# A change to a kernel

A Trainium2 kernel in Tile for eight cores. Each change is traced through the code before it is run; then its result is given, and at the end why.

## The inputs

From the reference program:

~~~python
kernel_name = 'mk_seq_preln_d1_jaxref_r4_ac9fea'
~~~

The reference program's inputs, by name, type and shape, before any split over the cores:

~~~text
L0_attn_hidden: bfloat16 [4, 1024, 256]
L0_attn_Wq: bfloat16 [256, 256]
L0_attn_Wk: bfloat16 [256, 256]
L0_attn_Wv: bfloat16 [256, 256]
L0_attn_Wo: bfloat16 [256, 256]
L0_ffn_gate_w: bfloat16 [8, 256]
L0_ffn_lb_bias: bfloat16 [8]
L0_ffn_expert_gate_w: bfloat16 [8, 128, 256]
L0_ffn_expert_up_w: bfloat16 [8, 128, 256]
L0_ffn_expert_down_w: bfloat16 [8, 256, 128]
L0_ffn_shared_gate_w: bfloat16 [256, 256]
L0_ffn_shared_up_w: bfloat16 [256, 256]
L0_ffn_shared_down_w: bfloat16 [256, 256]
~~~

## The kernel

This version passes the check below.

~~~python
import numpy as np
import concourse.bass as bass
import concourse.tile as tile
from concourse import mybir
from concourse.libnrt import (
    PhysicalAddress,
    get_dma_mask_from_physical,
    logical_to_physical_core_id,
)
BF = mybir.dt.bfloat16
F32 = mybir.dt.float32
F16 = mybir.dt.float16
F32R = mybir.dt.float32r
ACT = mybir.ActivationFunctionType
ALU = mybir.AluOpType
AX = mybir.AxisListType
GROUPS = [list(range(8))]
EPS = 1e-5
BIG = 1.0e30
SHIFT = 9.0
def input_shard_spec():
    r8 = ("core_a", "core_b", "hbm")
    return {
        "L0_ffn_expert_gate_w": (r8, None, None),
        "L0_ffn_expert_up_w": (r8, None, None),
        "L0_ffn_expert_down_w": (r8, None, None),
        "L0_ffn_shared_gate_w": (r8, None),
        "L0_ffn_shared_up_w": (r8, None),
        "L0_ffn_shared_down_w": (r8, None),
    }
def _consts():
    p = np.arange(128)[:, None]
    q = np.arange(64)[None, :]
    own = (p >= 64) & (p - 64 <= q)
    win = own | ((p < 64) & (p > q))
    par = ((np.arange(128) // 16) % 2)[:, None]
    full = np.concatenate([np.eye(128), np.ones((128, 128)), 1.0 - par, par], 1)
    bias = lambda ok: np.where(ok, -4.0 * SHIFT, -BIG)
    first = np.stack([np.concatenate([bias(own), bias(win)], 1), np.concatenate([bias(win)] * 2, 1)])
    addend = np.concatenate([np.eye(128), bias(win), bias(win)], 1)
    n = np.arange(128) + 1
    cap = np.full((2, 128, 4), 2.0 ** 14)
    cap[0, :, 0] = np.where(n == 1, 2.0 ** 23, np.where(n < 4, 2.0 ** 17, np.where(n < 64, 2.0 ** 15, 2.0 ** 14)))
    k = np.arange(192)[None, :]
    wide = np.where((k > p) & (k <= p + 64), 0.0, -BIG)
    return full.astype(np.float16), first, addend, (1.0 / cap).reshape(256, 4).astype(np.float32), wide
def kernel(tc, ins, outs):
    import ml_dtypes
    nc = tc.nc
    out = outs[0][:, :, :].flatten_outer_dims()
    x_d = ins["L0_attn_hidden"][:, :, :].flatten_outer_dims()
    full, first, addend, cap, wide = _consts()
    NCON = full.shape[1]
    i_d = nc.inline_tensor(addend.astype(ml_dtypes.bfloat16), name="itab")
    c_d = nc.inline_tensor(full, name="ctab")
    f_d = nc.inline_tensor(first.reshape(256, 128).astype(ml_dtypes.bfloat16), name="ftab")
    h_d = nc.inline_tensor(cap, name="captab")
    w_d = nc.inline_tensor(wide.astype(ml_dtypes.bfloat16), name="widetab")
    from contextlib import ExitStack
    es = ExitStack()
    with es:
        sb = es.enter_context(tc.sbuf_pool(name="sb", bufs=1))
        wk2 = es.enter_context(tc.sbuf_pool(name="wk2", bufs=2))
        main = es.enter_context(ExitStack())
        ps = main.enter_context(tc.psum_pool(name="ps", bufs=1))
        def bank(tag, shape, dt, name):
            return ps.tile(shape, dt, tag=tag, bufs={"s": 4, "n": 2, "tp": 1, "y": 1}[tag], name=name)
        PE, AC, DV = mybir.EngineType.PE, mybir.EngineType.Activation, mybir.EngineType.DVE
        main.enter_context(tc.manual_schedule(engines={PE, AC, DV}))
        sp_pid = nc.sync.partition_id()
        half = nc.sync.snap(sp_pid % 2)
        xt = sb.tile([128, 5, 256], BF, name="xt")
        con = sb.tile([128, NCON], F16, name="con")
        cb = sb.tile([128, 256], BF, name="cb")
        m0 = sb.tile([128, 128], BF, name="m0")
        wraw = sb.tile([128, 4, 2, 256], BF, name="wraw")
        eg = sb.tile([128, 256], BF, name="eg")
        eu = sb.tile([128, 256], BF, name="eu")
        ed = sb.tile([128, 2, 128], BF, name="ed")
        s4 = sb.tile([32, 3, 256], BF, name="s4")
        gw = sb.tile([8, 256], BF, name="gw")
        lb = sb.tile([128, 8], BF, name="lb")
        cap_t = sb.tile([128, 4], F32, name="cap_t")
        zz = sb.tile([128, 512], BF, name="zz")
        nc.vector.memset(zz[:], 0.0)
        nc.gpsimd.memset(xt[0:64, 0, :], 0.0)
        def load_w(eng, i, n):
            eng.dma_start(out=wraw[:, i, :, :], in_=ins[n][:, :].rearrange("(m p) d -> p m d", p=128))
        nc.sync.dma_start(
            out=xt[:, 1:5, :],
            in_=x_d[bass.ds(sp_pid * 512, 512), :].rearrange("(t p) d -> p t d", p=128),
        )
        nc.sync.dma_start(out=xt[64:128, 0, :], in_=x_d[bass.ds(sp_pid // 2 * 1024 + half * 448, 64), :])
        nc.scalar.dma_start(out=cb[:], in_=i_d[:, :])
        load_w(nc.scalar, 1, "L0_attn_Wk")
        load_w(nc.scalar, 0, "L0_attn_Wq")
        nc.gpsimd.dma_start(out=con[:], in_=c_d[:, :])
        load_w(nc.gpsimd, 2, "L0_attn_Wv")
        nc.gpsimd.dma_start(out=eg[:], in_=ins["L0_ffn_expert_gate_w"][0])
        nc.gpsimd.dma_start(out=eu[:], in_=ins["L0_ffn_expert_up_w"][0])
        nc.gpsimd.dma_start(
            out=ed[:], in_=ins["L0_ffn_expert_down_w"][0].rearrange("(m p) i -> p m i", p=128)
        )
        for i, n in enumerate(["L0_ffn_shared_gate_w", "L0_ffn_shared_up_w", "L0_ffn_shared_down_w"]):
            nc.sync.dma_start(out=s4[:, i, :], in_=ins[n][:, :])
        nc.sync.dma_start(out=m0[:], in_=f_d[bass.ds(half * 128, 128), :])
        nc.sync.dma_start(out=gw[:], in_=ins["L0_ffn_gate_w"][:, :])
        load_w(nc.sync, 3, "L0_attn_Wo")
        nc.gpsimd.dma_start(out=lb[:], in_=ins["L0_ffn_lb_bias"][:].partition_broadcast(128))
        nc.sync.dma_start(out=cap_t[:], in_=h_d[bass.ds(half * 128, 128), :])
        idb = cb[:, 0:128]
        idh = con[:, 0:128]
        ones = con[:, 128:256]
        epsT = sb.tile([128, 1], F32, name="epsT")
        nc.vector.memset(epsT[:], EPS)
        nc.scalar.preload_act_table_set("natural_log_exp_and_others")
        eo = sb.tile([128, 2], F32, name="eo")
        VW = sb.tile([128, 8, 16, 17], F16, name="VW")
        def warm(n):
            pz = bank("y", [128, 512], F32, "pz")
            for w in range(n):
                nc.tensor.matmul(pz[:], zz[:, 0:128], zz[:], start=(w == 0), stop=(w == n - 1))
        st1 = sb.tile([128, 5, 6], F32, name="st1")
        mv1 = sb.tile([128, 5, 2], F32, name="mv1")
        ln1 = sb.tile([128, 5], F32, name="ln1")
        rs1 = sb.tile([128, 5], F32, name="rs1")
        nm1 = sb.tile([128, 5], F32, name="nm1")
        xh = sb.tile([128, 5, 256], F16, name="xh")
        xT = sb.tile([128, 2, 512], BF, name="xT")
        wT = sb.tile([128, 4, 2, 256], BF, name="wT")
        pay = sb.tile([128, 960], BF, name="pay")
        allw = sb.tile([128, 8, 960], BF, name="allw")
        def turn_w(i, tag="s"):
            pt = bank(tag, [128, 2, 256], BF, "pt")
            for m in range(2):
                for k in range(2):
                    nc.tensor.transpose(
                        pt[:, k, m * 128:(m + 1) * 128], wraw[:, i, m, k * 128:(k + 1) * 128], idb
                    )
            return pt
        onerow = sb.tile([1, 128], F32, name="onerow")
        nc.vector.memset(onerow[:], 1.0)
        warm(8)
        for s in (1, 2, 3, 4, 0):
            nc.vector.bn_stats(st1[:, s, :], xt[:, s, :])
        for s in (1, 2, 3, 4, 0):
            nc.vector.bn_aggr(mv1[:, s, :], st1[:, s, :])
        for i in (1, 0, 2):
            pt = turn_w(i)
            nc.scalar.copy(wT[:, i, :, :], pt[:])
        px = bank("tp", [128, 2, 512], BF, "px")
        for k in range(2):
            for s in range(4):
                nc.tensor.transpose(px[:, k, s * 128:(s + 1) * 128], xt[:, s + 1, k * 128:(k + 1) * 128], idb)
        nc.vector.tensor_copy(xT[:], px[:])
        warm(2)
        nc.scalar.activation(ln1[:], mv1[:, :, 1], ACT.Ln, bias=epsT[:])
        nc.scalar.activation(rs1[:], ln1[:], ACT.Exp, scale=-0.5)
        nc.vector.scalar_tensor_tensor(nm1[:], mv1[:, :, 0], -1.0, rs1[:], ALU.mult, ALU.mult)
        for s in (1, 2, 0):
            nc.vector.tensor_scalar(
                xh[:, s, :], xt[:, s, :], mv1[:, s, 0:1], rs1[:, s:s + 1], ALU.subtract, ALU.mult
            )
        for s in (3, 4):
            nc.scalar.activation(
                xh[:, s, :], xt[:, s, :], ACT.Identity, bias=nm1[:, s:s + 1], scale=rs1[:, s:s + 1]
            )
        def share_weights():
            pp = bank("tp", [128, 960], BF, "pp")
            for k in range(2):
                nc.tensor.transpose(pp[:, k * 128:(k + 1) * 128], eg[:, k * 128:(k + 1) * 128], idb)
                nc.tensor.transpose(pp[:, 256 + k * 128:256 + (k + 1) * 128], eu[:, k * 128:(k + 1) * 128], idb)
                nc.tensor.transpose(pp[:, 512 + k * 128:512 + (k + 1) * 128], ed[:, k, :], idb)
            for k in range(2):
                for i in range(3):
                    nc.tensor.transpose(
                        pp[:, 768 + i * 64 + k * 32:768 + i * 64 + (k + 1) * 32],
                        s4[:, i, k * 128:(k + 1) * 128],
                        idb[0:32, 0:32],
                    )
            return pp
        def send_weights(pp):
            nc.vector.tensor_copy(pay[:], pp[:])
            with tc.collective(replica_groups=GROUPS, shared_outs=[allw[:]], sems=1) as cc:
                (wsem,) = cc.sems
                inc = cc.remote_dma_broadcast_einops(
                    allw[:], pay[:], remote_sem=wsem, repeat="R p f -> S p R f"
                )
                cc.wait_inc(wsem, inc, acquire=[allw[:]])
            shw = sb.tile([128, 4, 8, 32], BF, name="shw")
            nc.gpsimd.tensor_copy(
                shw[:].rearrange("p i r s -> p r i s"),
                allw[:, :, 768:896].rearrange("p r (i s) -> p r i s", i=4),
            )
            return shw
        pp = share_weights()
        xhT = sb.tile([128, 2, 640], F16, name="xhT")
        pxa = bank("n", [128, 2, 384], F16, "pxa")
        pxb = bank("n", [128, 2, 256], F16, "pxb")
        for s in (1, 2, 0, 3, 4):
            for k in range(2):
                dst = pxa[:, k, s * 128:(s + 1) * 128] if s < 3 else pxb[:, k, (s - 3) * 128:(s - 2) * 128]
                nc.tensor.transpose(dst, xh[:, s, k * 128:(k + 1) * 128], idh)
        pto = turn_w(3)
        nc.vector.tensor_copy(xhT[:, :, 64:384], pxa[:, :, 64:384])
        nc.scalar.copy(xhT[:, :, 384:640], pxb[:])
        nc.vector.tensor_copy(eo[:], con[:, 256:258])
        nc.vector.tensor_copy(wT[:, 3, :, :], pto[:])
        KT = [sb.tile([128, 2, 320], F32R, name="KT%d" % g) for g in range(2)]
        QT = [sb.tile([128, 2, 2, 4, 64], F32R, name="QT%d" % g) for g in range(2)]
        def project_qk(dst, i, lo, n):
            for t in range(2):
                for k in range(2):
                    nc.tensor.matmul(
                        dst[:, t, :], wT[:, i, k, t * 128:(t + 1) * 128], xhT[:, k, lo:lo + n],
                        start=(k == 0), stop=(k == 1),
                    )
        def split_q(eng, g, o, pq):
            src, dst = pq[:].rearrange("p t (b q) -> p t b q", b=4), QT[g][:, :, o, :, :]
            if eng is nc.scalar:
                eng.activation(dst, src, ACT.Copy, scale=eo[:, o:o + 1])
            else:
                eng.tensor_scalar(dst, src, eo[:, o:o + 1], None, ALU.mult)
        pq = bank("s", [128, 2, 256], F32, "pq")
        pkh = bank("y", [128, 2, 64], F32, "pkh")
        pk = bank("s", [128, 2, 256], F32, "pk")
        project_qk(pq, 0, 128, 256)
        project_qk(pkh, 1, 64, 64)
        project_qk(pk, 1, 128, 256)
        split_q(nc.scalar, 0, 0, pq)
        nc.vector.tensor_copy(KT[0][:, :, 0:64], pkh[:])
        split_q(nc.vector, 0, 1, pq)
        shw = send_weights(pp)
        nc.scalar.copy(KT[0][:, :, 64:320], pk[:])
        nc.vector.tensor_copy(KT[1][:, :, 0:64], KT[0][:, :, 256:320])
        def values(c, vec):
            pv = bank("n", [128, 2, 256], F32, "pv")
            for b in range(2):
                w = 2 * c + b
                for k in range(2):
                    nc.tensor.matmul(
                        pv[:, b, :], xhT[:, k, 64 + w * 64:192 + w * 64], wT[:, 2, k, :],
                        start=(k == 0), stop=(k == 1),
                    )
            pv4 = pv[:].rearrange("p b (h d) -> p (b h) d", h=16)
            vw = VW[:, 2 * c:2 * c + 2, :, 0:16].rearrange("p b h d -> p (b h) d")
            if vec:
                nc.vector.tensor_copy(vw, pv4)
            else:
                nc.scalar.copy(vw, pv4)
        gwT = sb.tile([128, 2, 8], BF, name="gwT")
        gwo = sb.tile([128, 2, 8], F16, name="gwo")
        sgw = sb.tile([128, 8], F32, name="sgw")
        def router_weights():
            pg = bank("tp", [128, 2, 8], BF, "pg")
            for k in range(2):
                nc.tensor.transpose(pg[:, k, :], gw[:, k * 128:(k + 1) * 128], idb[0:8, 0:8])
            nc.vector.tensor_copy(gwT[:], pg[:])
        def router_weights_b():
            po = bank("tp", [128, 4, 8], F32, "po")
            for d in range(2):
                for k in range(2):
                    nc.tensor.matmul(
                        po[:, d, :], wraw[:, 3, k, d * 128:(d + 1) * 128], gwT[:, k, :],
                        start=(k == 0), stop=(k == 1),
                    )
            for k in range(2):
                nc.tensor.matmul(po[:, 2, :], ones, gwT[:, k, :], start=(k == 0), stop=(k == 1))
            nc.vector.tensor_copy(gwo[:], po[:, 0:2, :])
            nc.vector.tensor_copy(sgw[:], po[:, 2, :])
        x1 = sb.tile([128, 4, 256], F32, name="x1")
        x2T = sb.tile([128, 2, 512], F16, name="x2T")
        nl = sb.tile([128, 4, 8], F32, name="nl")
        en = sb.tile([128, 4, 8], F32, name="en")
        sc = sb.tile([128, 4, 8], F32, name="sc")
        m8 = sb.tile([128, 4, 8], F32, name="m8")
        rp = sb.tile([128, 4, 8], F32, name="rp")
        den = sb.tile([128, 4, 1], F32, name="den")
        cat = sb.tile([128, 4, 2, 8], F16, name="cat")
        uns = sb.tile([128, 4, 8], BF, name="uns")
        rec = sb.tile([128, 4, 16], F32, name="rec")
        mv2 = sb.tile([128, 4, 2], F32, name="mv2")
        rs2 = sb.tile([128, 4], F32, name="rs2")
        an, aT, xh2, pys = {}, {}, {}, {}
        def scores(c):
            mk = (m0[:] if c == 0 else cb[:, 128:256]).unsqueeze(1).to_broadcast([128, 4, 128])
            S = [bank("s", [128, 2, 2, 2, 64], F32, "pS") for j in range(4)]
            for pS in S:
                nc.tensor.matmul(
                    pS[:].rearrange("p o t b q -> p (o t) (b q)"), idb, mk, start=True, stop=False
                )
            for t in range(2):
                for b in range(2):
                    w = c % 2 * 2 + b
                    for j in range(4):
                        rows = slice(32 * j, 32 * j + 32)
                        nc.tensor.matmul(
                            S[j][:, :, t, b, :], KT[c // 2][rows, t, w * 64:w * 64 + 128],
                            QT[c // 2][rows, t, :, w, :],
                            start=False, stop=(t == 1 and b == 1),
                        )
            return S
        def exps(S, js):
            out = []
            for j in js:
                pm = wk2.tile([128, 2, 2, 2, 64], F16, tag="M%d" % j, bufs=4, name="pm")
                nc.scalar.activation(pm[:], S[j][:], ACT.Exp, scale=0.25)
                out.append(pm)
            return out
        def weigh(c, P):
            nd = bank("n", [128, 16, 17], F32, "nd")
            for j in range(4):
                for t in range(2):
                    for o in range(2):
                        for b in range(2):
                            h = 8 * t + 2 * j + o
                            nc.tensor.matmul(
                                nd[64 * b:64 * b + 64, h, :], P[j][:, o, t, b, :], VW[:, 2 * c + b, h, :],
                                start=True, stop=True, tile_position=(0, 64 * b),
                            )
            nc.vector.reciprocal(rec[:, c, :], nd[:, 0:16, 16])
            an[c] = wk2.tile([128, 16, 16], F16, name="an")
            nc.vector.tensor_tensor(
                an[c][:], nd[:, 0:16, 0:16], rec[:, c, :].unsqueeze(2).to_broadcast([128, 16, 16]), ALU.mult
            )
        def turn_a(c, eng):
            tp = bank("tp", [128, 2, 128], F16, "tpa")
            for k in range(2):
                nc.tensor.transpose(
                    tp[:, k, :], an[c][:].rearrange("p h d -> p (h d)")[:, k * 128:(k + 1) * 128], idh
                )
            aT[c] = wk2.tile([128, 2, 128], F16, name="aT")
            (nc.scalar.copy if eng is nc.scalar else eng.tensor_copy)(aT[c][:], tp[:])
        def project(c):
            py = bank("s" if c else "y", [128, 264], F32, "py")
            y = py[:, 0:256]
            pys[c] = y
            for k in range(2):
                nc.tensor.matmul(
                    y[:, k * 128:(k + 1) * 128], xT[:, k, c * 128:(c + 1) * 128], idb,
                    start=(k == 0), stop=False,
                )
            for t in range(2):
                nc.tensor.matmul(y, aT[c][:, t, :], wT[:, 3, t, :], start=False, stop=(t == 1))
            lg = py[:, 256:264]
            for k in range(2):
                nc.tensor.matmul(
                    lg, xT[:, k, c * 128:(c + 1) * 128], gwT[:, k, :], start=(k == 0), stop=False
                )
            for t in range(2):
                nc.tensor.matmul(lg, aT[c][:, t, :], gwo[:, t, :], start=False, stop=(t == 1))
            st2 = wk2.tile([128, 6], F32, name="st2")
            nc.vector.bn_stats(st2[:], y)
            nc.vector.bn_aggr(mv2[:, c, :], st2[:])
            nc.vector.scalar_tensor_tensor(nl[:, c, :], sgw[:], mv2[:, c, 0:1], lg, ALU.mult, ALU.subtract)
        def norm_a(c):
            ln2 = wk2.tile([128, 1], F32, name="ln2")
            nc.scalar.activation(ln2[:], mv2[:, c, 1:2], ACT.Ln, bias=epsT[:])
            nc.scalar.activation(rs2[:, c:c + 1], ln2[:], ACT.Exp, scale=-0.5)
        def norm_b(c):
            xh2[c] = wk2.tile([128, 256], F16, name="xh2")
            nc.vector.tensor_scalar(
                xh2[c][:], pys[c], mv2[:, c, 0:1], rs2[:, c:c + 1], ALU.subtract, ALU.mult
            )
            nc.vector.scalar_tensor_tensor(nl[:, c, :], nl[:, c, :], rs2[:, c:c + 1], lb[:], ALU.mult, ALU.subtract)
        def keep(c):
            nc.scalar.copy(x1[:, c, :], pys[c])
        def route():
            nc.vector.tensor_scalar_add(en[:], en[:], 1.0)
            nc.vector.reciprocal(sc[:], en[:])
            for c in range(4):
                nc.vector.max(m8[:, c, :], sc[:, c, :])
            nc.vector.scalar_tensor_tensor(den[:], m8[:, :, 0:1], 1e-8, m8[:, :, 1:2], ALU.add, ALU.add)
            nc.vector.memset(m8[:, :, 2:8], -1.0)
            for c in range(4):
                nc.vector.match_replace(rp[:, c, :], m8[:, c, :], sc[:, c, :], -2.0)
            nc.vector.reciprocal(den[:], den[:])
            nc.vector.tensor_scalar(uns[:], rp[:], -2.0, -BIG, ALU.not_equal, ALU.mult)
            nc.vector.tensor_scalar(cat[:, :, 1, :], rp[:], -2.0, None, ALU.is_equal)
            nc.vector.tensor_tensor(sc[:], sc[:], den[:].to_broadcast([128, 4, 8]), ALU.mult)
            nc.vector.tensor_tensor(cat[:, :, 0, :], sc[:], cat[:, :, 1, :], ALU.mult)
        def turn_x2(c, vec=False):
            px2 = bank("y", [128, 2, 128], F16, "px2")
            for k in range(2):
                nc.tensor.transpose(px2[:, k, :], xh2[c][:, k * 128:(k + 1) * 128], idh)
            if vec:
                nc.vector.tensor_copy(x2T[:, :, c * 128:(c + 1) * 128], px2[:])
            else:
                nc.scalar.copy(x2T[:, :, c * 128:(c + 1) * 128], px2[:])
        hT = sb.tile([128, 10, 512], BF, name="hT")
        def ffn_banks(i):
            return bank("s", [128, 512], F32, "pgt"), bank("nny"[i % 3], [128, 512], F32, "put")
        def gate_up(i, pgt, put, lo=0, hi=512, parts="gu", src=None):
            masked = i >= 2 and src is None
            src = x2T if src is None else src
            for k in range(2) if "g" in parts else ():
                wg = shw[:, k, 4 * i:4 * i + 4, :] if i < 2 else allw[:, i - 2, k * 128:(k + 1) * 128]
                nc.tensor.matmul(
                    pgt[:, lo:hi], wg, src[:, k, lo:hi], start=(k == 0), stop=(k == 1 and not masked)
                )
            for k in range(2) if "u" in parts else ():
                wu = (
                    shw[:, 2 + k, 4 * i:4 * i + 4, :] if i < 2
                    else allw[:, i - 2, 256 + k * 128:256 + (k + 1) * 128]
                )
                nc.tensor.matmul(put[:, lo:hi], wu, src[:, k, lo:hi], start=(k == 0), stop=(k == 1))
        def silu(i, pgt):
            if i >= 2:
                for c in range(4):
                    nc.tensor.matmul(
                        pgt[:, c * 128:(c + 1) * 128], uns[:, c, i - 2:i - 1].to_broadcast([128, 128]), idb,
                        start=False, stop=(c == 3),
                    )
            sg = wk2.tile([128, 512], BF, name="sg")
            nc.scalar.activation(sg[:], pgt[:], ACT.Silu)
            return sg
        def times_up(i, put, sg):
            if i < 2:
                nc.vector.tensor_tensor(hT[:, i, :], put[:], sg[:], ALU.mult)
            else:
                nc.vector.scalar_tensor_tensor(
                    hT[:, i, :], sg[:], wm[:, i - 2:i - 1], put[:], ALU.mult, ALU.mult
                )
        wm = sb.tile([128, 8], F32, name="wm")
        def stats():
            pst = bank("tp", [1, 17], F32, "pst")
            for c in range(4):
                nc.tensor.matmul(pst[:, 0:16], ones[:, 0:1], cat[:, c, :, :], start=(c == 0), stop=(c == 3))
            nc.tensor.matmul(pst[:, 16:17], ones[:, 0:1], safe[:], start=True, stop=True)
            mys = sb.tile([1, 17], F32, name="mys")
            alls = sb.tile([1, 8, 17], F32, name="alls")
            nc.vector.tensor_copy(mys[:], pst[:])
            with tc.collective(replica_groups=GROUPS, shared_outs=[alls[:]], sems=1) as cc:
                (ssem,) = cc.sems
                inc = cc.remote_dma_broadcast_einops(
                    alls[:], mys[:], remote_sem=ssem, repeat="R p f -> S p R f"
                )
                cc.wait_inc(ssem, inc, acquire=[alls[:]])
            return alls
        def mean_weights(alls):
            tot = sb.tile([1, 17], F32, name="tot")
            nc.vector.tensor_reduce(tot[:], alls[:].rearrange("p r f -> p f r"), AX.X, ALU.add)
            cnt = sb.tile([1, 8], F32, name="cnt")
            nc.vector.tensor_scalar_max(cnt[:], tot[:, 8:16], 1.0)
            nc.vector.reciprocal(cnt[:], cnt[:])
            nc.vector.tensor_tensor(cnt[:], tot[:, 0:8], cnt[:], ALU.mult)
            pw = bank("tp", [128, 8], F32, "pw")
            nc.tensor.matmul(pw[:], onerow[:], cnt[:], start=True, stop=True)
            nc.vector.tensor_copy(wm[:], pw[:])
            nc.vector.tensor_scalar(flag[:], tot[:, 16:17], 65536.0, None, ALU.not_equal)
        flag = sb.tile([1, 1], mybir.dt.int32, name="flag")
        safe = sb.tile([128, 1], F16, name="safe")
        def check_rows():
            low = sb.tile([128, 4, 16], F32, name="low")
            fit = sb.tile([128, 4, 16], F32, name="fit")
            nc.gpsimd.tensor_scalar(low[:], rec[:], 2.0 ** -23, None, ALU.is_ge)
            nc.gpsimd.tensor_tensor(fit[:], rec[:], cap_t[:].unsqueeze(2).to_broadcast([128, 4, 16]), ALU.mult)
            nc.gpsimd.tensor_scalar(fit[:], fit[:], 1.0, None, ALU.is_le)
            nc.gpsimd.tensor_tensor(fit[:], fit[:], low[:], ALU.mult)
            nc.gpsimd.tensor_tensor(low[:, 0:2, :], fit[:, 0:2, :], fit[:, 2:4, :], ALU.add)
            w = 16
            nc.gpsimd.tensor_tensor(fit[:, 0, :], low[:, 0, :], low[:, 1, :], ALU.add)
            while w > 2:
                w //= 2
                nc.gpsimd.tensor_tensor(fit[:, 0, 0:w], fit[:, 0, 0:w], fit[:, 0, w:2 * w], ALU.add)
            nc.gpsimd.tensor_tensor(safe[:], fit[:, 0, 0:1], fit[:, 0, 1:2], ALU.add)
        P = {}
        S = scores(0)
        P[0] = exps(S, range(4))
        S = scores(1)
        pq = bank("y", [128, 2, 256], F32, "pq")
        pk = bank("n", [128, 2, 256], F32, "pk")
        project_qk(pq, 0, 384, 256)
        project_qk(pk, 1, 384, 256)
        P[1] = exps(S, (0, 1))
        nc.scalar.copy(KT[1][:, :, 64:320], pk[:])
        P[1] += exps(S, (2, 3))
        nc.vector.tensor_copy(VW[:, :, :, 16], ones)
        split_q(nc.vector, 1, 0, pq)
        split_q(nc.vector, 1, 1, pq)
        values(0, True)
        S = scores(2)
        weigh(0, P[0])
        P[2] = exps(S, range(4))
        values(1, False)
        S = scores(3)
        P[3] = exps(S, range(4))
        turn_a(0, nc.vector)
        weigh(1, P[1])
        router_weights()
        values(2, False)
        router_weights_b()
        project(0)
        turn_a(1, nc.scalar)
        norm_a(0)
        weigh(2, P[2])
        norm_b(0)
        keep(0)
        values(3, False)
        project(1)
        turn_a(2, nc.scalar)
        norm_a(1)
        weigh(3, P[3])
        check_rows()
        keep(1)
        project(2)
        turn_a(3, nc.scalar)
        norm_a(2)
        norm_b(1)
        turn_x2(0)
        g0 = ffn_banks(0)
        g1 = ffn_banks(1)
        gate_up(0, *g0, 0, 128)
        project(3)
        norm_a(3)
        turn_x2(1)
        gate_up(1, *g1, 0, 128)
        gate_up(0, *g0, 128, 256)
        norm_b(2)
        norm_b(3)
        turn_x2(2)
        gate_up(1, *g1, 128, 256)
        gate_up(0, *g0, 256, 384)
        gate_up(1, *g1, 256, 384)
        turn_x2(3, True)
        nc.scalar.activation(en[:], nl[:], ACT.Exp)
        keep(2)
        keep(3)
        route()
        gate_up(0, *g0, 384, 512)
        gate_up(1, *g1, 384, 512)
        g = ffn_banks(2)
        gate_up(2, *g, parts="g")
        times_up(0, g0[1], silu(0, g0[0]))
        times_up(1, g1[1], silu(1, g1[0]))
        alls = stats()
        gate_up(2, *g, parts="u")
        g = {2: g, 3: ffn_banks(3)}
        gate_up(3, *g[3])
        for i in range(2, 10):
            if i == 6:
                unsafe = nc.values_load(flag[0:1, 0:1], min_val=0, max_val=1)
            sg = silu(i, g[i][0])
            if i < 8:
                g[i + 2] = ffn_banks(i + 2)
                gate_up(i + 2, *g[i + 2])
            if i == 2:
                mean_weights(alls)
            times_up(i, g[i][1], sg)
        ob = sb.tile([128, 4, 256], BF, name="ob")
        go = sb.tile([128, 8, 4, 256], BF, name="go")
        pd = [bank("s", [128, 256], F32, "pd") for c in range(4)]
        def down(c, i):
            rhs = allw[:, :, 896 + i * 32:896 + (i + 1) * 32] if i < 2 else allw[:, i - 2, 512:768]
            nc.tensor.matmul(
                pd[c][:], hT[:, i, c * 128:(c + 1) * 128], rhs, start=(i == 0), stop=(i == 9)
            )
        for c in (0, 1):
            for i in range(9):
                down(c, i)
        for c in range(4):
            for i in range(9 if c < 2 else 0, 10):
                down(c, i)
            nc.vector.tensor_tensor(ob[:, c, :], pd[c][:], x1[:, c, :], ALU.add)
        o4 = out.rearrange("(r c p) d -> p r c d", p=128, c=4)
        with tc.collective(replica_groups=GROUPS, shared_outs=[go[:]], sems=4) as cc:
            for arm in tc.SwitchCoreId([mybir.EngineType.Pool, mybir.EngineType.SP, mybir.EngineType.Activation], n=256):
                rank = arm.logical % 8
                root = logical_to_physical_core_id(arm.logical - rank, arm.node_id_4)
                pa = PhysicalAddress.from_phys(root, node_id=arm.node_id_4)
                if rank == 0:
                    cc.wait_entry_barrier(synchronizes=[go[:]])
                    for c in range(4):
                        total = 0
                        for r in range(1, 8):
                            src = logical_to_physical_core_id(arm.logical + r, arm.node_id_4)
                            total += bin(get_dma_mask_from_physical(src, root)).count("1")
                        cc.wait_inc(cc.sems[c], total, acquire=[go[:, :, c, :]], block_collective=False)
                        nc.scalar.dma_start(out=o4[:, 0, c, :], in_=ob[:, c, :])
                        nc.sync.dma_start(out=o4[:, 1:8, c, :], in_=go[:, 1:8, c, :])
                else:
                    for c in range(4):
                        cc.remote_dma(
                            go[:, rank, c, :], ob[:, c, :], remote_sem=cc.sems[c],
                            pid=pa.pnc, routing_id=pa.rid,
                            dma_engine_mask=get_dma_mask_from_physical(arm.pa.phys, root),
                        )
        main.close()
        with tc.If(unsafe != 0), tc.sbuf_pool(name="fs", bufs=1) as fs, tc.sbuf_pool(
            name="fw", bufs=1
        ) as fw, tc.psum_pool(name="fp", bufs=2) as fp:
            ew = nc.vector
            w32 = fs.tile([128, 4, 2, 256], F32, name="w32")
            ew.tensor_copy(w32[:], wT[:])
            id32 = fs.tile([128, 128], F32, name="id32")
            ew.tensor_copy(id32[:], idb)
            gw32 = fs.tile([128, 2, 8], F32, name="gw32")
            ew.tensor_copy(gw32[:], gwT[:])
            lb32 = fs.tile([128, 8], F32, name="lb32")
            ew.tensor_copy(lb32[:], lb[:])
            one32 = fs.tile([128, 1], F32, name="one32")
            ew.memset(one32[:], 1.0)
            win = fs.tile([128, 192], BF, name="win")
            nc.sync.dma_start(out=win[:], in_=w_d[:, :])
            wmask = fs.tile([128, 192], F32, name="wmask")
            ew.tensor_copy(wmask[:], win[:])
            xkT = fs.tile([128, 2, 192], F32, name="xkT")
            ew.memset(xkT[:], 0.0)
            x1all = fs.tile([128, 32, 256], F32, name="x1all")
            x2all = fs.tile([128, 32, 256], F16, name="x2all")
            selall = fs.tile([128, 32, 8], F32, name="selall")
            ftot = fs.tile([1, 16], F32, name="ftot")
            ew.memset(ftot[:], 0.0)
            def fbank(shape, dt, tag):
                return fp.tile(shape, dt, tag=tag, name="f" + tag)
            def layernorm(dst, src):
                st = fw.tile([128, 6], F32, name="fst")
                mv = fw.tile([128, 2], F32, name="fmv")
                rs = fw.tile([128, 1], F32, name="frs")
                ew.bn_stats(st[:], src)
                ew.bn_aggr(mv[:], st[:])
                nc.scalar.activation(rs[:], mv[:, 1:2], ACT.Ln, bias=epsT[:])
                nc.scalar.activation(rs[:], rs[:], ACT.Exp, scale=-0.5)
                ew.tensor_scalar(dst, src, mv[:, 0:1], rs[:], ALU.subtract, ALU.mult)
            def turn(dst, src):
                pt = fbank([128, 2, 128], F32, "a")
                for k in range(2):
                    nc.tensor.transpose(pt[:, k, :], src[:, k * 128:(k + 1) * 128], id32[:])
                ew.tensor_copy(dst, pt[:])
            def attend(i):
                fx = fw.tile([128, 256], BF, name="fx")
                nc.sync.dma_start(out=fx[:], in_=x_d[bass.ds(i * 128, 128), :])
                fh = fw.tile([128, 256], F32, name="fh")
                layernorm(fh[:], fx[:])
                turn(xkT[:, :, 64:192], fh[:])
                fq = fw.tile([128, 2, 2, 128], F32, name="fq")
                fk = fw.tile([128, 2, 192], F32, name="fk")
                for t in range(2):
                    pq = fbank([128, 128], F32, "b")
                    pk = fbank([128, 192], F32, "c")
                    for k in range(2):
                        nc.tensor.matmul(
                            pq[:], w32[:, 0, k, t * 128:(t + 1) * 128], xkT[:, k, 64:192],
                            start=(k == 0), stop=(k == 1),
                        )
                    for k in range(2):
                        nc.tensor.matmul(
                            pk[:], w32[:, 1, k, t * 128:(t + 1) * 128], xkT[:, k, :],
                            start=(k == 0), stop=(k == 1),
                        )
                    for o in range(2):
                        ew.tensor_scalar(fq[:, t, o, :], pq[:], eo[:, o:o + 1], None, ALU.mult)
                    ew.tensor_copy(fk[:, t, :], pk[:])
                fva = fw.tile([128, 256], F32, name="fva")
                fvb = fw.tile([64, 256], F32, name="fvb")
                for dst, lo, n in ((fva, 0, 128), (fvb, 128, 64)):
                    pv = fbank([n, 256], F32, "b")
                    for k in range(2):
                        nc.tensor.matmul(
                            pv[:], xkT[:, k, lo:lo + n], w32[:, 2, k, :], start=(k == 0), stop=(k == 1)
                        )
                    ew.tensor_copy(dst[:], pv[:])
                fa = fw.tile([128, 256], F32, name="fa")
                for h in range(16):
                    t, j, o = h // 8, h % 8 // 2, h % 2
                    rows = slice(32 * j, 32 * j + 32)
                    pS = fbank([128, 192], F32, "c")
                    nc.tensor.matmul(pS[:], fq[rows, t, o, :], fk[rows, t, :], start=True, stop=True)
                    sm = fw.tile([128, 192], F32, name="fsm")
                    mx = fw.tile([128, 1], F32, name="fmx")
                    dn = fw.tile([128, 1], F32, name="fdn")
                    ew.scalar_tensor_tensor(sm[:], pS[:], 0.25, wmask[:], ALU.mult, ALU.add)
                    ew.tensor_reduce(mx[:], sm[:], AX.X, ALU.max)
                    ew.tensor_scalar(sm[:], sm[:], mx[:], None, ALU.subtract)
                    nc.scalar.activation(sm[:], sm[:], ACT.Exp)
                    ew.tensor_reduce(dn[:], sm[:], AX.X, ALU.add)
                    ew.reciprocal(dn[:], dn[:])
                    pt = fbank([128, 2, 128], F32, "a")
                    nc.tensor.transpose(pt[:, 0, :], sm[:, 0:128], id32[:])
                    nc.tensor.transpose(pt[0:64, 1, :], sm[:, 128:192], id32[:])
                    pT = fw.tile([128, 2, 128], F32, name="fpT")
                    ew.tensor_copy(pT[:, 0, :], pt[:, 0, :])
                    ew.tensor_copy(pT[0:64, 1, :], pt[0:64, 1, :])
                    po = fbank([128, 16], F32, "b")
                    nc.tensor.matmul(po[:], pT[:, 0, :], fva[:, h * 16:h * 16 + 16], start=True, stop=False)
                    nc.tensor.matmul(po[:], pT[0:64, 1, :], fvb[:, h * 16:h * 16 + 16], start=False, stop=True)
                    ew.tensor_scalar(fa[:, h * 16:h * 16 + 16], po[:], dn[:], None, ALU.mult)
                ew.tensor_copy(xkT[:, :, 0:64], xkT[:, :, 128:192])
                ew.tensor_copy(wmask[:, 0:64], win[:, 0:64])
                faT = fw.tile([128, 2, 128], F32, name="faT")
                turn(faT[:], fa[:])
                py = fbank([128, 256], F32, "c")
                for t in range(2):
                    nc.tensor.matmul(py[:], faT[:, t, :], w32[:, 3, t, :], start=(t == 0), stop=(t == 1))
                f1 = fw.tile([128, 256], F32, name="f1")
                ew.tensor_tensor(f1[:], py[:], fx[:], ALU.add)
                ew.tensor_copy(x1all[:, bass.ds(i, 1), :].rearrange("p o d -> p (o d)"), f1[:])
                f2 = fw.tile([128, 256], F32, name="f2")
                layernorm(f2[:], f1[:])
                f2T = fw.tile([128, 2, 128], F32, name="f2T")
                turn(f2T[:], f2[:])
                ew.tensor_copy(
                    x2all[:, bass.ds(i, 1), :].rearrange("p o d -> p (o d)"), f2T[:].rearrange("p k t -> p (k t)")
                )
                pl = fbank([128, 8], F32, "b")
                for k in range(2):
                    nc.tensor.matmul(pl[:], f2T[:, k, :], gw32[:, k, :], start=(k == 0), stop=(k == 1))
                fl = fw.tile([128, 8], F32, name="fl")
                f8 = fw.tile([128, 8], F32, name="f8")
                fr = fw.tile([128, 8], F32, name="fr")
                fd = fw.tile([128, 1], F32, name="fd")
                fc = fw.tile([128, 2, 8], F32, name="fc")
                ew.tensor_tensor(fl[:], pl[:], lb32[:], ALU.add)
                nc.scalar.activation(fl[:], fl[:], ACT.Exp, scale=-1.0)
                ew.tensor_scalar_add(fl[:], fl[:], 1.0)
                ew.reciprocal(fl[:], fl[:])
                ew.max(f8[:], fl[:])
                ew.scalar_tensor_tensor(fd[:], f8[:, 0:1], 1e-8, f8[:, 1:2], ALU.add, ALU.add)
                ew.memset(f8[:, 2:8], -1.0)
                ew.match_replace(fr[:], f8[:], fl[:], -2.0)
                ew.reciprocal(fd[:], fd[:])
                ew.tensor_scalar(fc[:, 1, :], fr[:], -2.0, None, ALU.is_equal)
                ew.scalar_tensor_tensor(fc[:, 0, :], fl[:], fd[:], fc[:, 1, :], ALU.mult, ALU.mult)
                ew.tensor_copy(selall[:, bass.ds(i, 1), :].rearrange("p o d -> p (o d)"), fc[:, 1, :])
                pt = fbank([1, 16], F32, "c")
                nc.tensor.matmul(pt[:], one32[:], fc[:].rearrange("p a e -> p (a e)"), start=True, stop=True)
                ew.tensor_tensor(ftot[:], ftot[:], pt[:], ALU.add)
            with tc.For_i(0, 4, 1) as b:
                ew.memset(wmask[:, 0:64], -BIG)
                with tc.For_i(0, 8, 1) as t:
                    attend(b * 8 + t)
            fcnt = fs.tile([1, 8], F32, name="fcnt")
            fwm = fs.tile([128, 8], F32, name="fwm")
            ew.tensor_scalar_max(fcnt[:], ftot[:, 8:16], 1.0)
            ew.reciprocal(fcnt[:], fcnt[:])
            ew.tensor_tensor(fcnt[:], ftot[:, 0:8], fcnt[:], ALU.mult)
            pw = fbank([128, 8], F32, "b")
            nc.tensor.matmul(pw[:], onerow[:], fcnt[:], start=True, stop=True)
            ew.tensor_copy(fwm[:], pw[:])
            with tc.For_i(0, 32, 1) as i:
                xT2 = fw.tile([128, 2, 128], F16, name="xT2")
                ew.tensor_copy(
                    xT2[:].rearrange("p k t -> p (k t)"), x2all[:, bass.ds(i, 1), :].rearrange("p o d -> p (o d)")
                )
                cf = fw.tile([128, 8], F32, name="cf")
                ew.tensor_tensor(cf[:], selall[:, bass.ds(i, 1), :].rearrange("p o d -> p (o d)"), fwm[:], ALU.mult)
                acc = fw.tile([128, 256], F32, name="acc")
                ew.tensor_copy(acc[:], x1all[:, bass.ds(i, 1), :].rearrange("p o d -> p (o d)"))
                for e in range(10):
                    pg = fbank([128, 128], F32, "a")
                    pu = fbank([128, 128], F32, "b")
                    gate_up(e, pg, pu, 0, 128, src=xT2)
                    sg = fw.tile([128, 128], F32, name="fsg")
                    nc.scalar.activation(sg[:], pg[:], ACT.Silu)
                    fhT = fw.tile([128, 128], BF, name="fhT")
                    ew.tensor_tensor(fhT[:], pu[:], sg[:], ALU.mult)
                    pd_ = fbank([128, 256], F32, "c")
                    rhs = allw[:, :, 896 + e * 32:896 + (e + 1) * 32] if e < 2 else allw[:, e - 2, 512:768]
                    nc.tensor.matmul(pd_[:], fhT[:], rhs, start=True, stop=True)
                    if e < 2:
                        ew.tensor_tensor(acc[:], pd_[:], acc[:], ALU.add)
                    else:
                        ew.scalar_tensor_tensor(acc[:], pd_[:], cf[:, e - 2:e - 1], acc[:], ALU.mult, ALU.add)
                fo = fw.tile([128, 256], BF, name="fo")
                ew.tensor_copy(fo[:], acc[:])
                nc.sync.dma_start(out=out[bass.ds(i * 128, 128), :], in_=fo[:])
~~~

## The check

Each version is built for the chip and then run in the instruction-level simulator with its race detector on. The run must end, and the outputs must be finite and agree with the reference within bounds. A version can fail by a data race, a semaphore race, a deadlock, NaN or inf, wrong values, a read of memory that it has not written, or a refusal by the build. The simulator fills memory that was never written with NaN and refuses most reads of bytes that still belong to an earlier tile. Tile gives a tile its slot at its first write; tiles of one tag take their slots in the order in which the code first writes them, while other ready work may be reordered; a deadlock over slots is found when the kernel is built.

## Change 1, to the kernel above

~~~diff
--- before.py
+++ after.py
@@ -282,10 +282,12 @@
         mv2 = sb.tile([128, 4, 2], F32, name="mv2")
         rs2 = sb.tile([128, 4], F32, name="rs2")
         an, aT, xh2, pys = {}, {}, {}, {}
-        def scores(c):
+        def scores(c, between=None):
             mk = (m0[:] if c == 0 else cb[:, 128:256]).unsqueeze(1).to_broadcast([128, 4, 128])
             S = [bank("s", [128, 2, 2, 2, 64], F32, "pS") for j in range(4)]
-            for pS in S:
+            for n, pS in enumerate(S):
+                if n == 2 and between:
+                    between()
                 nc.tensor.matmul(
                     pS[:].rearrange("p o t b q -> p (o t) (b q)"), idb, mk, start=True, stop=False
                 )
@@ -332,7 +334,7 @@
             aT[c] = wk2.tile([128, 2, 128], F16, name="aT")
             (nc.scalar.copy if eng is nc.scalar else eng.tensor_copy)(aT[c][:], tp[:])
         def project(c):
-            py = bank("s" if c else "y", [128, 264], F32, "py")
+            py = bank("s", [128, 264], F32, "py")
             y = py[:, 0:256]
             pys[c] = y
             for k in range(2):
@@ -358,10 +360,15 @@
             nc.scalar.activation(ln2[:], mv2[:, c, 1:2], ACT.Ln, bias=epsT[:])
             nc.scalar.activation(rs2[:, c:c + 1], ln2[:], ACT.Exp, scale=-0.5)
         def norm_b(c):
-            xh2[c] = wk2.tile([128, 256], F16, name="xh2")
-            nc.vector.tensor_scalar(
-                xh2[c][:], pys[c], mv2[:, c, 0:1], rs2[:, c:c + 1], ALU.subtract, ALU.mult
-            )
+            xh2[c] = wk2.tile([128, 256], F16, name="xh2", bufs=4)
+            if c < 2:
+                nm2 = wk2.tile([128, 1], F32, name="nm2")
+                nc.gpsimd.tensor_scalar(nm2[:], mv2[:, c, 0:1], rs2[:, c:c + 1], -1.0, ALU.mult, ALU.mult)
+                nc.scalar.activation(xh2[c][:], pys[c], ACT.Identity, bias=nm2[:], scale=rs2[:, c:c + 1])
+            else:
+                nc.vector.tensor_scalar(
+                    xh2[c][:], pys[c], mv2[:, c, 0:1], rs2[:, c:c + 1], ALU.subtract, ALU.mult
+                )
             nc.vector.scalar_tensor_tensor(nl[:, c, :], nl[:, c, :], rs2[:, c:c + 1], lb[:], ALU.mult, ALU.subtract)
         def keep(c):
             nc.scalar.copy(x1[:, c, :], pys[c])
@@ -380,7 +387,7 @@
             nc.vector.tensor_tensor(sc[:], sc[:], den[:].to_broadcast([128, 4, 8]), ALU.mult)
             nc.vector.tensor_tensor(cat[:, :, 0, :], sc[:], cat[:, :, 1, :], ALU.mult)
         def turn_x2(c, vec=False):
-            px2 = bank("y", [128, 2, 128], F16, "px2")
+            px2 = bank("tp" if c == 2 else "y", [128, 2, 128], F16, "px2")
             for k in range(2):
                 nc.tensor.transpose(px2[:, k, :], xh2[c][:, k * 128:(k + 1) * 128], idh)
             if vec:
@@ -467,59 +474,55 @@
         P = {}
         S = scores(0)
         P[0] = exps(S, range(4))
-        S = scores(1)
         pq = bank("y", [128, 2, 256], F32, "pq")
         pk = bank("n", [128, 2, 256], F32, "pk")
         project_qk(pq, 0, 384, 256)
         project_qk(pk, 1, 384, 256)
-        P[1] = exps(S, (0, 1))
-        nc.scalar.copy(KT[1][:, :, 64:320], pk[:])
-        P[1] += exps(S, (2, 3))
         nc.vector.tensor_copy(VW[:, :, :, 16], ones)
         split_q(nc.vector, 1, 0, pq)
+        S = scores(1, lambda: values(0, True))
         split_q(nc.vector, 1, 1, pq)
-        values(0, True)
+        nc.scalar.copy(KT[1][:, :, 64:320], pk[:])
+        P[1] = exps(S, range(4))
+        weigh(0, P[0])
+        values(1, False)
         S = scores(2)
-        weigh(0, P[0])
         P[2] = exps(S, range(4))
-        values(1, False)
-        S = scores(3)
-        P[3] = exps(S, range(4))
         turn_a(0, nc.vector)
         weigh(1, P[1])
         router_weights()
         values(2, False)
         router_weights_b()
+        S = scores(3)
+        P[3] = exps(S, range(4))
+        turn_a(1, nc.vector)
         project(0)
-        turn_a(1, nc.scalar)
         norm_a(0)
         weigh(2, P[2])
-        norm_b(0)
-        keep(0)
         values(3, False)
         project(1)
+        norm_b(0)
         turn_a(2, nc.scalar)
         norm_a(1)
         weigh(3, P[3])
         check_rows()
-        keep(1)
+        turn_x2(0)
         project(2)
+        norm_b(1)
         turn_a(3, nc.scalar)
         norm_a(2)
-        norm_b(1)
-        turn_x2(0)
+        turn_x2(1)
+        project(3)
+        norm_b(2)
+        norm_a(3)
         g0 = ffn_banks(0)
         g1 = ffn_banks(1)
-        gate_up(0, *g0, 0, 128)
-        project(3)
-        norm_a(3)
-        turn_x2(1)
-        gate_up(1, *g1, 0, 128)
-        gate_up(0, *g0, 128, 256)
-        norm_b(2)
+        gate_up(0, *g0, 0, 256)
+        keep(0)
+        keep(1)
+        turn_x2(2)
         norm_b(3)
-        turn_x2(2)
-        gate_up(1, *g1, 128, 256)
+        gate_up(1, *g1, 0, 256)
         gate_up(0, *g0, 256, 384)
         gate_up(1, *g1, 256, 384)
         turn_x2(3, True)
~~~

### Trace

1. The diff in order.
- `scores` gains `between`, called before the third mask matmul; tag "s" banks.
- `project` always takes `py` from "s"; chunk 0 used "y".
- `norm_b`: `xh2` gets `bufs=4`; for c < 2 a Pool op writes `nm2` and ACT writes `xh2[c]` from `pys[c]`.
- `turn_x2(2)` takes "tp" instead of "y".
- The main sequence is reordered: `scores(1)` and `scores(3)` later, `values(0)` inside `scores(1)`, projections earlier, `keep(0)` and `keep(1)` after the first `gate_up`, and `gate_up(0)` and `gate_up(1)` over columns 0:256 at once.

2. Ordering rule. `manual_schedule(engines={PE, AC, DV})` fixes the order on three engines; Pool is outside it. PSUM slots are s 4, n 2, tp 1, y 1, eight banks in all. The cycle to look for here is a slot holder whose reader sits, on its own engine, behind something that waits on the blocked writer.

3. First part, tags n and y. `pq` takes "y" after `pkh`, which DVE read into `KT[0]`. `pk` takes one "n" slot; the earlier `pxa` and `pxb` are both read. `scores(1)` needs four "s" slots freed by the four `exps(S, range(4))` of chunk 0, which precede it on ACT. Two masks go out, then `values(0, True)` writes `pv` into the second "n" slot, so it does not need `pk` freed. DVE order is ones into `VW`, split 0, copy of `pv`, split 1; none of these waits on a later PE item.

4. Does the interleaved `pv` disturb the open groups of `scores(1)`? The masks open with `start=True` in their own "s" banks and `pv` is in an "n" bank. The Trainium skill's PSUM page says that a first matmul clears bits of its own bank only, so the groups stand.

5. `weigh(0, P[0])` needs "n": `pk` is freed by the ACT copy into `KT[1][:, :, 64:320]`, placed before `exps` of chunk 1. It reads `VW[:, 0:2]`, with columns 0:16 from `values(0)` and column 16 from the ones copy, both earlier. `values(1)` takes an "n" slot too; the copies that read `pk` and `pv` 0, on ACT and DVE, are both placed earlier. `scores(2)` reads `KT[1]` and both halves of `QT[1]`; columns 0:64 of `KT[1]` came from `KT[0]` earlier. All written.

6. Middle. "tp" runs tpa 0, pg, po, tpa 1, each read on DVE before the next write. `values(2)` and `weigh(1)` alternate in "n" with readers earlier on ACT or DVE. `scores(3)` needs `exps` of chunk 2, ahead of it on ACT. `project(0)` needs `aT[0]`, `gwT`, `gwo` and `sgw`, which are made before it, and a slot freed by `exps` of chunk 3.

7. Two-buffer tiles. `an[2]` needs `an[0]` read by `turn_a(0)`, done; `an[3]` needs `an[1]`, read by `turn_a(1)` before `project(0)`. `aT[2]` needs `aT[0]`, last read in `project(0)`; `aT[3]` needs `aT[1]`, last read in `project(1)`. Each reader precedes on PE.

8. The new `norm_b`. `nm2` is mv2 mean × rs2 × −1 in fp32 SBUF on Pool, so no PSUM operand reaches GpSimd. ACT computes rs·y − mean·rs, the same value as subtract then multiply. The `Identity` function was already used with a [P,1] bias and scale. `rs2[:, c:c+1]` is written by `norm_a(c)`, which comes before `norm_b(c)` for both c = 0 and c = 1. Two `nm2` tiles fill two slots.

9. Could Pool order block? `check_rows` waits for `rec` from `weigh(3)`, and the Pool work for shared weights waits for the peers. `weigh(3)` on DVE follows `project(1)` and the `nl` update of `norm_b(0)`, neither of which needs the `nm2` of chunk 1. On ACT, `norm_b(0)` precedes the copy of `turn_a(2)`, but `nm2` of chunk 0 needs only `mv2` and `rs2`. If Pool were to place it after `check_rows`, `weigh(3)` would still be needed first: PE does `weigh(3)` after `turn_a(2)`, whose tp write needs only the DVE read of tpa 1, and its "n" slots are the one of `nd` 2, read on DVE, and the one of `pv` 3, copied on ACT ahead of `norm_b(0)`. No cycle either way.

10. Is `py` read by two engines at once? DVE reads `lg` and ACT reads `y` in one bank. Both belong to one tile; Tile serialises two engines on the same bank of a tensor, which closes the collision.

11. The "s" tag at the end: py0, py1, py2 and py3 fill all four slots. Then `gate_up(0, *g0, 0, 256)` makes the first write of a fifth tile, while `keep(0)`, the last reader of py0, comes later in the text. Is that a deadlock? `keep(0)` is on ACT, and before it ACT has the copy of `turn_x2(1)` and `norm_a(3)`. These need the PE transposes of `turn_x2(1)` and `project(3)`, both ahead of the `gate_up` on PE, and the DVE `bn_aggr` of chunk 3, ahead of any wait on `gate_up`. So ACT reaches `keep(0)` while PE waits, and py0 is released.

12. Next, PE runs `turn_x2(2)` on "tp": tpa 3 was copied by ACT before `norm_a(2)`, and `xh2[2]` comes from DVE `norm_b(2)`, which needs only `norm_a(2)`. Then `gate_up(1)` needs py1, freed by `keep(1)`, which sits on ACT before the copy of `turn_x2(2)`. py2 and py3 stay until `keep(2)` and `keep(3)`, ahead of the next "s" tile, that of `ffn_banks(2)`. The ACT `Exp` into `en` before them needs `nl` from `norm_b(3)`, without any later PE work. The order holds.

13. The "n" tiles `put` 0 and `put` 1 follow `nd` 3 and `pv` 3, both read. "y" carries px2 0, 1, 3 with copies between, then the `put` of i = 2. "tp" after px2 2 goes to `pst`, with the copy earlier on ACT.

14. Data for the wide `gate_up`: columns 0:256 of `x2T` come from `turn_x2(0)` and `turn_x2(1)`; 256:384 from `turn_x2(2)`. For i < 2 each column group closes at k = 1, so later starts in the bank clear bits of finished groups only, not data.

15. Space: `xh2` grows by two 512-byte buffers, plus `nm2`; small. All four `keep` calls still run, so `x1` is complete before `ob`.

16. The riskiest new access is the first write of `pgt` 0 with all "s" slots held; ACT reaching `nc.scalar.copy(x1[:, c, :], pys[c])` with no dependence on that write closes it. No fault was found, so the forecast is that the version should pass, the remaining doubt being the builder's handling of that late release.

Verdict before the run: it passes the check (chance of passing: 85 in 100).

### Result

The version passed the check.

## Why change 1 passed

A near version deadlocked:

~~~text
concourse.bass_interp.DeadlockException: Deadlock detected!
Tile px2_689 (needed by I-690, InstMatmult from kernel.py::392) is waiting for a slot of tag 'y' of pool 'ps' (bufs=1); all of that tag's slots are held by py_557.
If the tiles on a line above must be live at the same time, raise bufs= for their tag or give some of them another tag.
Core 0, ins I-691, InstMatmult from kernel.py::392 deadlocked waiting for instruction I-690, InstMatmult from kernel.py::392 to start in instruction I-691
Core 0, ins I-692, InstTensorCopy from kernel.py::396 deadlocked waiting for instruction I-691, InstMatmult from kernel.py::392 to complete in instruction I-692
[cut]
~~~

From that version to this one:

~~~diff
--- before.py
+++ after.py
@@ -335,5 +335,5 @@
             (nc.scalar.copy if eng is nc.scalar else eng.tensor_copy)(aT[c][:], tp[:])
         def project(c):
-            py = bank("s" if c else "y", [128, 264], F32, "py")
+            py = bank("s", [128, 264], F32, "py")
             y = py[:, 0:256]
             pys[c] = y
~~~

The change moves `keep(0)` and `keep(1)`, which read `pys[c]`, to after `gate_up(0, *g0, 0, 256)`, while `turn_x2(0)` now runs before `project(2)`. So chunk 0's `py` stays live across three more projections. What keeps this right is `py = bank("s", [128, 264], F32, "py")`: tag "s" has four slots, one for each of the four `py` tiles. "y" was then last held by `pq`, which the two `split_q` calls on DVE have already read, so `px2` gets it.

The near version kept `"s" if c else "y"`. Its message says `px2_689` waits for the one slot of "y", held by `py_557`; only chunk 0 puts its `py` in "y" there, and the next tile of that tag in the code is the `px2` of `turn_x2(0)`. The last reader of that `py`, `keep(0)`, stands on ACT behind the `nc.scalar.copy` into `x2T`, which needs that same `px2`: a cycle. The rule comes from the code's `bufs` table and the fixed ACT order of `manual_schedule`; the message confirms the slot wait, and its printed lines do not show `keep(0)`.

The kernel before the change also put this `py` in "y", but there `keep(0)` came directly after `norm_b(0)`, well ahead of `turn_x2(0)`.

The next tight place is the fifth "s" tile: `pgt` of `g0` waits for `keep(0)`, and ACT reaches that with PE work issued earlier.

On a chip. No chip run of this version is shown, and a pass in the simulator leaves that open.

The trace in hindsight. The forecast was right. Step 11 closes the remaining slot risk: before `keep(0)`, the latest PE work that ACT needs is `turn_x2(1)` and `project(3)`, both ahead of `gate_up(0, *g0, 0, 256)` on PE. The trace is incomplete on the point the near run exposes: step 1 notes that chunk 0 used "y", and step 13 lists px2 0, 1 and 3 on "y", but no step asks what a `py` left there would do to `turn_x2(0)`. Step 16 names the "s" wait as riskiest instead. The pass settles its doubt about that late release. Step 9's alternative Pool order is a hypothesis that was not run on its own.

To carry over. When a change moves the last reader of a PSUM tile later under a fixed engine order, check that the tile's tag has a slot to spare for every tile first written before that reader, or else that neither the reader nor the work it is queued behind needs one of those tiles, or any work placed after the blocked first write on its engine.
